# A change to a kernel

A Trainium2 kernel in raw Bass. Each change is traced through the code before it is run; then its result is given, and at the end why.

## The inputs

From the reference program:

~~~python
kernel_name = 'mk_audio_tower_d1_tok_audfeat768_r4_4d8de6'
~~~

The reference program's inputs, by name, type and shape:

~~~text
x: float32 [64, 125, 192]
L0_tok_w: float32 [192, 192]
L0_attn_w_qkv: float32 [192, 576]
L0_attn_b_qkv: float32 [576]
L0_attn_w_l: float32 [12, 12]
L0_attn_b_l: float32 [12]
L0_attn_w_w: float32 [12, 12]
L0_attn_b_w: float32 [12]
L0_attn_w_proj: float32 [192, 192]
L0_attn_b_proj: float32 [192]
L0_ffn_gate_weight: float32 [16, 192]
L0_ffn_Wg: float32 [16, 768, 192]
L0_ffn_Wu: float32 [16, 768, 192]
L0_ffn_Wd: float32 [16, 192, 768]
L0_ffn_Ws_g: float32 [384, 192]
L0_ffn_Ws_u: float32 [384, 192]
L0_ffn_Ws_d: float32 [192, 384]
~~~

## The kernel

This version passes the check below. Parts that the changes do not touch are left out, as marked.

~~~python
from contextlib import ExitStack, contextmanager
import concourse.bass as bass
from concourse import mybir
ALU = mybir.AluOpType
ACT = mybir.ActivationFunctionType
AX = mybir.AxisListType
F32 = mybir.dt.float32
F32R = mybir.dt.float32r
BF16 = mybir.dt.bfloat16
I32 = mybir.dt.int32
U32 = mybir.dt.uint32
BATCH, FRAMES, C = 64, 125, 192
POOL = 2
WIN = (FRAMES - POOL) // POOL + 1
HEADS = 12
HD = C // HEADS
EXPERTS = 16
F_EXP = 4 * C
F_SH = F_EXP // 2
TOKENS = BATCH * WIN
TOP_K = 2
CAP = -(-TOKENS * TOP_K // EXPERTS)
LN_EPS = 1e-5
KC = 2
HC = C // KC
SEQS = 2
TT = SEQS * WIN
TILES = TOKENS // TT
HALF = HEADS // 2
PAIRS = HEADS // 2
SECOND = 64
SP_ = SECOND + WIN
ROW = C + EXPERTS
GROUP = 4
GT = GROUP * TT
GROUPS = TILES // GROUP
FC_SH = F_SH // 128
FC_EXP = F_EXP // 128
MAIN = 128
REM = C - MAIN
VR = 2 * WIN + 1
CONSTS = 4
IDS_GROUP = 6
LO_DVE = 4
SPLIT_GROUP = 7
IN_PIECES, DOWN_PIECES = 4, 2
SLOTS = CAP // GROUP
HI = CAP // 16
LO = 16
SEARCH = 15
PER_GROUP = 3
SEARCH_GROUPS = SEARCH // PER_GROUP
ROUTE_GROUP, HOT_GROUP = SEARCH_GROUPS, SEARCH_GROUPS + 1
SPREAD = GROUPS
TABLE_STEPS = 3 * SPREAD + 3
LEAD, LOOP_FROM, LOOP_TO, LAST = -3, 4, 28, TILES + 3
def count_ge(eng, sem, value):
    if isinstance(value, int) and value <= 0:
        return
    eng.wait_ge(sem, value)
def live(i, off):
    return not isinstance(i, int) or 0 <= i + off < TILES
def upto(t, off):
    if isinstance(t, int):
        return min(t + off + 1, TILES)
    return t + (off + 1)
@contextmanager
def by_two(eng, start, end):
    with eng.Fori(0, (end - start) // 2) as half:
        yield half * 2 + start
def pipeline(eng, body):
    for i in range(LEAD, LOOP_FROM):
        body(i, i % 2)
    with by_two(eng, LOOP_FROM, LOOP_TO) as r:
        body(r, 0)
        body(r + 1, 1)
    for i in range(LOOP_TO, LAST):
        body(i, i % 2)
def audio_tower(nc, xT, xp, w_tok, w_qkv, b_qkv, w_l, b_l, w_w, b_w, w_proj, b_proj,
                w_gate, w_main, w_rem, wd, wsg, wsu, wsd, out):
    out_rows = out.rearrange("b n c -> (b n) c")
    rows_dram = nc.dram_tensor("rows_scratch", (TOKENS, ROW), F32, kind="Internal").ap()
    score_dram = nc.dram_tensor("score_scratch", (EXPERTS, TOKENS), F32, kind="Internal").ap()
    ids_dram = nc.dram_tensor("ids_scratch", (EXPERTS, CAP), I32, kind="Internal").ap()
    with ExitStack() as ctx:
        ctx.enter_context(nc.allow_non_contiguous_dma(reason="layout of small tables"))
        def sb(name, shape, dt=F32, scope=ctx):
            return scope.enter_context(nc.sbuf_tensor(name, shape, dt))
        def sem(name):
            return ctx.enter_context(nc.semaphore(name))
        def sems(name, n=2):
            return [sem(f"{name}{i}") for i in range(n)]
        bank = [ctx.enter_context(nc.psum_tensor(f"bank{i}", [128, 512], F32)) for i in range(8)]
# ... lines 94 to 109 left out
        onehot_sum = sb("onehot_sum", [128, 128])
        before = sb("before", [128, 128])
        zeros = sb("zeros", [128, CAP])
        iota_p = sb("iota_p", [TT, 1])
        iota_t = sb("iota_t", [TT, TILES, EXPERTS], BF16)
        score = sb("score", [128, CAP])
        idx_all = sb("idx_all", [SLOTS, EXPERTS, GROUP], I32)
        att = ExitStack()
# ... lines 118 to 155 left out
        above = sb("above", [128, CAP])
        equal = sb("equal", [128, CAP])
        scan = sb("scan", [128, CAP])
        picked = sb("picked", [128, CAP])
        totals = sb("totals", [128, 2])
        room = sb("room", [128, 3])
        act_sh = [sb(f"act_sh{p}", [128, FC_SH, GT]) for p in range(2)]
        silu = [sb(f"silu{p}", [128, GT]) for p in range(2)]
        base = [sb(f"base{p}", [TT, GROUP, C]) for p in range(2)]
        ids = sb("ids", [HI, EXPERTS, LO], I32)
        id_part = sb("id_part", [HI, EXPERTS, LO])
        idx_g = [sb(f"idx_g{p}", [SLOTS, GROUP], I32) for p in range(2)]
        idx_s = [sb(f"idx_s{p}", [SLOTS, GROUP], I32) for p in range(2)]
        xg = [sb(f"xg{p}", [SLOTS, GROUP, ROW]) for p in range(2)]
# ... lines 170 to 172 left out
        act_full = [act_sh[p][:, 0, :] for p in range(2)]
        TE = TILES * EXPERTS
        hot = ExitStack()
        pos_i = sb("pos_i", [TT, TE], I32, hot)
        pos_j = sb("pos_j", [TT, TE], I32, hot)
        pos_hi = sb("pos_hi", [TT, TE], BF16, hot)
        pos_lo = sb("pos_lo", [TT, TE], BF16, hot)
        hot_hi = sb("hot_hi", [TT, HI, TE], BF16, hot)
        hot_id = sb("hot_id", [TT, 2, LO, TE], BF16, hot)
        hot.close()
        w_hi = [sb(f"w_hi{p}", [128, 2, 2, F_EXP], F32R) for p in range(2)]
        w_lo = [sb(f"w_lo{p}", [128, 2, 2, F_EXP], F32R) for p in range(2)]
# ... lines 185 to 196 left out
        ps_g, ps_u, ps_y, ps_x = bank[0:2], bank[2:4], bank[4:6], bank[6:8]
# ... lines 198 to 203 left out
        const_pool = sem("const_pool")
# ... lines 205 to 262 left out
        route_seq = sem("route_seq")
# ... lines 264 to 266 left out
        sel_mm = sem("sel_mm")
        pos_ready = sem("pos_ready")
        posT_mm = sem("posT_mm")
        hot_lo_ready = sem("hot_lo_ready")
        hot_tile_ready = sem("hot_tile_ready")
        hot_ready = sem("hot_ready")
        ids_mm = sem("ids_mm")
        ids_ready = sem("ids_ready")
        ids_stored = sem("ids_stored")
        idx_loaded = sem("idx_loaded")
        idx_g_ready = sem("idx_g_ready")
        idx_s_ready = sem("idx_s_ready")
        gathered = sems("gathered")
# ... lines 280 to 298 left out
                     (("sp", nc.sync), ("pool", nc.gpsimd), ("pe", nc.tensor), ("dve", nc.vector))}
        def attention_over(eng):
            for s in (hn2T_ready, row_ready, gate_tanh, score_ready, prob_ready, hn2_ready, oT_ready,
                      o_ready, oT_mm, o_mm, r_mm, sct_mm, gate_mm, pt_mm, v_mm, vs0_ready, vs1_ready, ks0_ready,
                      ks1_ready, probT_ready, rstd2_ready, exp_done, hn2T_mm):
                eng.wait_ge(s, TILES)
            for s in row_stored:
                eng.wait_ge(s, 32 * (TILES // 2))
        def scale_values(eng, p, s):
            shape = [VR, PAIRS, HEADS, HD]
            return eng.tensor_tensor(
                vs[p][:, s, 0:PAIRS, :].rearrange("p j (g d) -> p j g d", d=HD),
                v_sb[p][:, s, :].rearrange("p (g d) -> p g d", d=HD).unsqueeze(1).to_broadcast(shape),
                mix_out[:].unsqueeze(3).to_broadcast(shape), ALU.mult)
        def stored_of(t, p, off):
            if isinstance(t, int):
                return 32 * ((t + off - p) // 2 + 1)
            return 16 * t + 16 * (off - p + 2)
        def apart(eng):
            eng.sem_inc(own_waits[eng.engine], 1)
        block = ctx.enter_context(nc.Block())
        @block.sync
        def _(sp):
            def load_x(t, p):
                count_ge(sp, dT_ready, upto(t, -2))
                apart(sp)
                count_ge(sp, pool_seq, 5 * upto(t, -2))
                apart(sp)
                sp.dma_start(xT_in[p][:], xT[t]).then_inc(x_loaded[p], 16)
                sp.dma_start(xp_in[p][:], xp[t]).then_inc(x_loaded[p], 16)
# ... lines 329 to 342 left out
            def load_ffn():
                sp.dma_start(w_gate_sb[:], w_gate.rearrange(halves, k=KC)).then_inc(ffn_loaded, 16)
                sp.dma_start(wsg_sb[:], wsg.rearrange(halves, k=KC)).then_inc(ffn_loaded, 16)
                sp.dma_start(wsu_sb[:], wsu.rearrange(halves, k=KC)).then_inc(ffn_loaded, 16)
                sp.dma_start(wsd_sb[:], wsd.rearrange("(f p) n -> p f n", p=128)).then_inc(ffn_loaded, 16)
            def load_in(e):
                sp.dma_start(raw_in[:, :, 0, :], w_main[e]).then_inc(in_loaded, 16)
                sp.dma_start(raw_in[0:REM, :, 1, :], w_rem[e]).then_inc(in_loaded, 16)
                sp.dma_start(raw_in[REM:2 * REM, :, 1, :], w_rem[e]).then_inc(in_loaded, 16)
            def load_down(e):
                sp.dma_start(raw_down[:], wd[e]).then_inc(down_loaded, 16)
            def load_scores(c):
                for p in range(2):
                    sp.wait_ge(row_stored[p], 32 * (GROUP * (c + 1) // 2))
                sp.dma_start(score[c * EXPERTS:(c + 1) * EXPERTS, :],
                             score_dram[:, c * CAP:(c + 1) * CAP]).then_inc(score_loaded, 16)
            def step(i, par):
                if live(i, -3):
# ... lines 361 to 378 left out
            def store_base(g, p):
                sp.wait_ge(sh_base, 2 * g + 2)
                apart(sp)
                sp.dma_start(out_rows[bass.ds(g * GT, GT), :].rearrange("(j p) c -> p j c", p=TT),
                             base[p][:]).then_inc(base_stored[p], 16)
            with by_two(sp, 0, IDS_GROUP) as g:
                store_base(g, 0)
                store_base(g + 1, 1)
            sp.wait_ge(ids_ready, 1)
            sp.dma_start(ids_dram.rearrange("e (h l) -> h e l", l=LO), ids[:]).then_inc(ids_stored, 16)
            sp.wait_ge(ids_stored, 16)
            sp.dma_start(idx_all[:], ids_dram.rearrange("e (p j) -> p e j", j=GROUP)).then_inc(idx_loaded, 16)
            for g in range(IDS_GROUP, GROUPS):
                store_base(g, g % 2)
            def next_expert(e):
                sp.wait_ge(w_lo_ready, IN_PIECES * e)
                apart(sp)
                load_in(e)
                sp.wait_ge(down_lo_ready, DOWN_PIECES * e)
                apart(sp)
                load_down(e)
# ... lines 400 to 405 left out
        def _(pool):
            def routing_tables(n):
                pool.wait_ge(const_pool, CONSTS + n)
                if n < 2:
                    pool.memset((onehot_sum, before)[n][:], 0.0).then_inc(const_pool, 1)
                elif n < 1 + 2 * SPREAD:
                    pool.affine_select(out=onehot_sum[:], in_=onehot_sum[:], compare_op=ALU.not_equal, fill=1.0,
                                       base=(n - 1 - SPREAD) * EXPERTS, pattern=[[-1, 128]],
                                       channel_multiplier=1).then_inc(const_pool, 1)
                elif n < 3 * SPREAD:
                    pool.affine_select(out=before[:], in_=before[:], compare_op=ALU.not_equal, fill=1.0,
                                       base=(n - 2 * SPREAD) * EXPERTS, pattern=[[-1, 128]],
                                       channel_multiplier=1).then_inc(const_pool, 1)
                elif n == 3 * SPREAD:
                    pool.memset(zeros[:], 0.0).then_inc(const_pool, 1)
                elif n == 3 * SPREAD + 1:
                    pool.iota(iota_p[:], [[0, 1]], base=0, channel_multiplier=1,
                              allow_small_or_imprecise_dtypes=True).then_inc(const_pool, 1)
                else:
                    pool.iota(iota_t[:], [[1, TILES], [0, EXPERTS]], base=0, channel_multiplier=0,
                              allow_small_or_imprecise_dtypes=True).then_inc(const_pool, 1)
            pool.memset(ident[:], 0.0).then_inc(const_pool, 1)
            pool.memset(minus_half[:], -0.5).then_inc(const_pool, 1)
            pool.memset(probT_both[:], 1.0).then_inc(const_pool, 1)
            pool.wait_ge(const_pool, 3)
            pool.affine_select(out=ident[:], in_=ident[:], compare_op=ALU.not_equal, fill=1.0,
                               base=0, pattern=[[-1, 128]], channel_multiplier=1).then_inc(const_pool, 1)
            def step(i, par):
                if live(i, -2):
# ... lines 435 to 445 left out
                if live(i, 1):
# ... lines 447 to 451 left out
                    pool.tensor_tensor(ks[p][0:HC, 1], kT[p][:, 1, :].unsqueeze(1).to_broadcast([HC, HEADS, TT]),
                                       mix_in[:, 1, :].unsqueeze(2).to_broadcast([HC, HEADS, TT]),
                                       ALU.mult).then_inc(ks1_ready, 1)
                if live(i, 2):
                    t, p = i + 2, par
# ... lines 457 to 462 left out
                        routing_tables(n)
            pipeline(pool, step)
            attention_over(pool)
            pool.wait_ge(const_pool, CONSTS + TABLE_STEPS)
            for l in range(LO - LO_DVE):
                pool.wait_ge(hot_lo_ready, l + 1)
                pool.tensor_tensor(hot_id[:, 0, l, :], hot_id[:, 0, l, :], iota_t[:].rearrange("p t e -> p (t e)"),
                                   ALU.mult).then_inc(hot_tile_ready, 1)
            def gather(e, p):
                count_ge(pool, gathered[p], 32 * e - 32 * p)
                apart(pool)
                pool.tensor_copy(idx_g[p][:], idx_all[:, bass.ds(e, 1), :].rearrange("p a j -> p (a j)")
                                 ).then_inc(idx_g_ready, 1)
                count_ge(pool, xgT_mm, e - 1)
                count_ge(pool, top_ready, e - 1)
                pool.wait_ge(idx_g_ready, e + 1)
                apart(pool)
                for j in range(GROUP):
                    pool.indirect_dma_start(out=xg[p][:, j, :], out_offset=None, in_=rows_dram,
                                            in_offset=bass.IndirectOffsetOnAxis(
                                                ap=idx_g[p][:, j:j + 1].bitcast(U32), axis=0)
                                            ).then_inc(gathered[p], 16)
            def scatter(e, p):
# ... lines 486 to 492 left out
                for j in range(GROUP):
                    pool.indirect_dma_start(out=out_rows, out_offset=bass.IndirectOffsetOnAxis(
                        ap=idx_s[p][:, j:j + 1].bitcast(U32), axis=0),
                        in_=yo[p][:, j, :], in_offset=None, compute_op=ALU.add).then_inc(scattered, 16)
            pool.wait_ge(idx_loaded, 16)
            gather(0, 0)
            gather(1, 1)
            for s in base_stored:
                pool.wait_ge(s, 16 * (GROUPS // 2))
            def turn(e, p):
                gather(e + 1, 1 - p)
                scatter(e - 1, 1 - p)
# ... lines 505 to 512 left out
        def _(act):
            for k in range(KC):
                act.dma_start(mix_in[:, k, :], w_l[k * HALF:(k + 1) * HALF, :].unsqueeze(1)
                              .to_broadcast([HALF, HD, HEADS])).then_inc(mix_in_loaded, 16)
            act.dma_start(bl_row[HC:HC + 1, :], b_l).then_inc(mix_in_loaded, 16)
            act.wait_ge(const_pool, CONSTS)
            act.wait_ge(const_dve, 8)
            def exponentials(t, p, b):
                act.wait_ge(max_ready, 2 * upto(t, -1) + (b + 1))
                for g in range(HALF):
                    h = HALF * b + g
                    ins = nc.scalar.activation(prob[p][:, h, :], ps_s[b][0:SP_, g * WIN:(g + 1) * WIN], ACT.Exp,
                                               bias=minus_max[p][:, h:h + 1], accum_out=ssum[p][:, h:h + 1])
                return ins
            def step(i, par):
# ... lines 528 to 548 left out
                if live(i, 1):
# ... lines 550 to 554 left out
                    count_ge(act, s_mm, 2 * upto(t, -2))
                    nc.scalar.mul(qT[p][0:HC], ps_qk[:, 0:2, :], float(HD) ** -0.5).then_inc(q_ready, 1)
                if live(i, -3):
                    t, p = i - 3, (par + 1) % 2
# ... lines 559 to 606 left out
            def shared_silu(n, b):
                act.wait_ge(sh_g_mm, n + 1)
                count_ge(act, sh_act, n - 1)
                nc.scalar.activation(silu[b][:], ps_g[b][:, 0:GT], ACT.Silu).then_inc(sh_silu, 1)
# ... lines 611 to 616 left out
            def split_high(e, p, m):
                act.wait_ge(in_loaded, 48 * e + 48)
                count_ge(act, u_mm, FC_EXP * (e - 1))
                nc.scalar.copy(w_hi[p][:, m], raw_in[:, m]).then_inc(w_hi_ready, 1)
            act.wait_ge(ids_mm, 1)
            split_high(0, 0, 0)
            split_high(0, 0, 1)
            for n in range(FC_SH * SPLIT_GROUP, FC_SH * GROUPS):
                shared_silu(n, n % 2)
            def split_down(e, p):
                act.wait_ge(down_loaded, 16 * e + 16)
                count_ge(act, y_mm, GROUP * (e - 1))
                nc.scalar.copy(w_down[p][:, :, 0, :], raw_down[:]).then_inc(down_hi_ready, 1)
            def x_high(e, p):
                act.wait_ge(xgT_mm, e + 1)
                count_ge(act, u_mm, FC_EXP * (e - 1))
                nc.scalar.copy(x_hi[p][:], ps_x[0][0:MAIN, 0:CAP]).then_inc(x_hi_ready, 1)
                nc.scalar.copy(x_rem[p][0:REM], ps_x[1][0:REM, 0:CAP]).then_inc(x_hi_ready, 1)
            def expert_silu(e, f):
                act.wait_ge(g_mm, FC_EXP * e + (f + 1))
                count_ge(act, act_ready, FC_EXP * e + (f - 1))
                nc.scalar.activation(silu[f % 2][:], ps_g[f % 2][:, 0:CAP], ACT.Silu).then_inc(silu_ready, 1)
            def act_high(e, p, f):
                act.wait_ge(act_ready, FC_EXP * e + (f + 1))
                if f == 0:
                    count_ge(act, y_mm, GROUP * (e - 1))
                nc.scalar.copy(act_hi[p][:, f, :], act_full[f % 2]).then_inc(act_hi_ready, 1)
# ... lines 644 to 675 left out
        def _(dve):
            def loaded_of(t, p):
                return 32 * ((t - p) // 2 + 1) if isinstance(t, int) else 16 * t + 16 * (2 - p)
            def difference(t, p):
                dve.wait_ge(x_loaded[p], loaded_of(t, p))
                count_ge(dve, pool_mm, upto(t, -2))
                dve.tensor_tensor(dT[p][:], xT_in[p][:, :, 0, :], xT_in[p][:, :, 1, :],
                                  ALU.subtract).then_inc(dT_ready, 1)
            def variance(stats, seq, n, var_ready):
                dve.wait_ge(seq, n)
                apart(dve)
                dve.bn_aggr(stats[:, 6:8], stats[:, 0:6]).then_inc(seq, 1)
                dve.wait_ge(seq, n + 1)
                dve.tensor_scalar(stats[:, 8:9], stats[:, 7:8], LN_EPS, None, ALU.add).then_inc(var_ready, 1)
            def normalised(dst, src, stats, rstd):
                return dve.tensor_scalar(dst, src, stats[:, 6:7], rstd[:, 0:1], ALU.subtract, ALU.mult)
            def scaled_keys(t, p):
                if isinstance(t, int) and t < 2:
                    dve.wait_ge(mix_in_loaded, 16 * (KC + 1))
                    dve.tensor_copy(ks[p][HC:HC + 1, 0], bl_row[HC:HC + 1, :].unsqueeze(2)
                                    .to_broadcast([1, HEADS, TT]))
                dve.wait_ge(k_ready, upto(t, 0))
                count_ge(dve, s_mm, 2 * upto(t, -2))
                dve.tensor_tensor(ks[p][0:HC, 0], kT[p][:, 0, :].unsqueeze(1).to_broadcast([HC, HEADS, TT]),
                                  mix_in[:, 0, :].unsqueeze(2).to_broadcast([HC, HEADS, TT]),
                                  ALU.mult).then_inc(ks0_ready, 1)
# ... lines 702 to 706 left out
            def greatest(p, b):
                dve.tensor_reduce(minus_max[p][:, HALF * b:HALF * (b + 1)],
                                  ps_s[b][0:SP_, 0:HALF * WIN].rearrange("p (g m) -> p g m", m=WIN),
                                  AX.X, ALU.max, negate=True).then_inc(max_ready, 1)
# ... lines 711 to 785 left out
            def try_bits(s):
                dve.tensor_tensor(cand[:], thr[:].to_broadcast([128, 3]), bits[:], ALU.bitwise_or
                                  ).then_inc(find_seq, 1)
                dve.wait_ge(find_seq, 7 * s + 5)
                for k, unused in enumerate((above, equal, picked)):
                    dve.tensor_scalar(unused[:], score[:], cand[:, k:k + 1].bitcast(F32), 0.0, ALU.is_ge, ALU.add,
                                      accum_out=count[:, k:k + 1]).then_inc(counted, 1)
            def keep_bits(s):
                dve.wait_ge(count_sum, s + 1)
                dve.tensor_scalar(enough[:], ps_x[0][:, 8:11], float(CAP), None, ALU.is_ge).then_inc(find_seq, 1)
                for k in range(3):
                    dve.wait_ge(find_seq, 7 * s + 6 + k)
                    dve.copy_predicated(thr[:], enough[:, k:k + 1], cand[:, k:k + 1]).then_inc(find_seq, 1)
                dve.tensor_scalar(bits[:], bits[:], 2, None, ALU.logical_shift_right).then_inc(find_seq, 1)
                dve.wait_ge(find_seq, 7 * s + 10)
                dve.engine_nop().then_inc(find_seq, 1)
                dve.wait_ge(find_seq, 7 * s + 11)
            def shared_act(n, b, p, f):
                dve.wait_ge(sh_silu, n + 1)
                dve.wait_ge(sh_u_mm, n + 1)
                dve.tensor_tensor(act_sh[p][:, f, :], silu[b][:], ps_u[b][:, 0:GT], ALU.mult).then_inc(sh_act, 1)
            def shared_out(g, p, half):
                dve.wait_ge(sh_y_mm, 2 * g + half + 1)
                dve.tensor_tensor(base[p][:, 2 * half:2 * half + 2, :],
                                  h_all[:, bass.ds(GROUP * g + 2 * half, 2), :],
                                  ps_y[half][0:TT, 0:2 * C].rearrange("p (j c) -> p j c", c=C),
                                  ALU.add).then_inc(sh_base, 1)
            def free_base(g, p):
                if g >= 2:
                    dve.wait_ge(base_stored[p], 16 * (g // 2))
            def shared_group(g, slot, out_first=0):
                n, p = FC_SH * g, g % 2
                b = n % 2
                if g >= 2:
                    dve.wait_ge(sh_y_mm, 2 * g - 2)
                slot(0)
                slot(1)
                shared_act(n, b, p, 0)
                slot(2)
                slot(3)
                if g > 0:
                    free_base(g - 1, 1 - p)
                    shared_out(g - 1, 1 - p, 0)
                    shared_out(g - 1, 1 - p, 1)
                slot(4)
                slot(5)
                shared_act(n + 1, 1 - b, p, 1)
                slot(6)
                slot(7)
                shared_act(n + 2, b, p, 2)
            for g in range(SEARCH_GROUPS):
                def search(k):
                    if k // 2 < PER_GROUP:
                        (try_bits, keep_bits)[k % 2](PER_GROUP * g + k // 2)
                shared_group(g, search)
            dve.wait_ge(const_pool, CONSTS + TABLE_STEPS)
            thr_f = thr[:].bitcast(F32)
            dve.tensor_scalar(above[:], score[:], thr_f, 0.0, ALU.is_gt, ALU.add,
                              accum_out=totals[:, 0:1]).then_inc(route_seq, 1)
            dve.tensor_scalar(equal[:], score[:], thr_f, 0.0, ALU.is_equal, ALU.add,
                              accum_out=totals[:, 1:2]).then_inc(totals_ready, 1)
            dve.wait_ge(totals_ready, 1)
            dve.tensor_tensor_scan(scan[:], equal[:], zeros[:], 0.0, ALU.add, ALU.add).then_inc(route_seq, 1)
            def route(k):
                if k == 1:
                    dve.wait_ge(eq_mm, 1)
                    dve.tensor_scalar(room[:, 0:1], ps_x[0][:, 1:2], -1.0, float(CAP), ALU.mult, ALU.add
                                      ).then_inc(route_seq, 1)
                    dve.wait_ge(route_seq, 3)
                    dve.tensor_tensor(room[:, 1:2], room[:, 0:1], ps_x[0][:, 3:4],
                                      ALU.subtract).then_inc(route_seq, 1)
                    dve.wait_ge(route_seq, 4)
                    dve.scalar_tensor_tensor(out=equal[:], in0=scan[:], scalar=room[:, 1:2], in1=equal[:],
                                             op0=ALU.is_le, op1=ALU.mult).then_inc(route_seq, 1)
                    dve.wait_ge(route_seq, 5)
                    dve.tensor_tensor(picked[:], above[:], equal[:], ALU.add).then_inc(route_seq, 1)
                    dve.wait_ge(route_seq, 6)
                    dve.tensor_tensor_scan(scan[:], picked[:], zeros[:], 0.0, ALU.add, ALU.add
                                           ).then_inc(route_seq, 1)
                    dve.wait_ge(route_seq, 7)
                    dve.tensor_copy(room[:, 2:3], scan[:, CAP - 1:CAP]).then_inc(sel_total, 1)
                if k == 4:
                    dve.wait_ge(sel_mm, 1)
                    dve.scalar_tensor_tensor(out=above[:], in0=scan[:], scalar=ps_x[0][:, 4:5], in1=picked[:],
                                             op0=ALU.add, op1=ALU.mult).then_inc(pos_ready, 1)
                if k == 6:
                    dve.wait_ge(posT_mm, 1)
                    dve.tensor_scalar(pos_i[:].rearrange("p (c j e) -> p j c e", j=GROUP, e=EXPERTS),
                                      ps_x[1][0:TT, :].rearrange("p (j c e) -> p j c e", j=GROUP, e=EXPERTS),
                                      -1.0, None, ALU.add).then_inc(route_seq, 1)
                    dve.wait_ge(route_seq, 8)
                    dve.tensor_scalar(pos_j[:], pos_i[:], 4, None, ALU.arith_shift_right).then_inc(route_seq, 1)
                    dve.tensor_scalar(pos_i[:], pos_i[:], LO - 1, None, ALU.bitwise_and).then_inc(route_seq, 1)
                if k == 7:
                    dve.wait_ge(route_seq, 10)
                    dve.tensor_copy(pos_hi[:], pos_j[:]).then_inc(route_seq, 1)
                    dve.tensor_copy(pos_lo[:], pos_i[:]).then_inc(route_seq, 1)
            shared_group(ROUTE_GROUP, route)
            dve.wait_ge(route_seq, 12)
            def one_hot(k):
                for l in range(2 * k, 2 * k + 2):
                    dve.tensor_scalar(hot_id[:, 0, l, :], pos_lo[:], float(l), None,
                                      ALU.is_equal).then_inc(hot_lo_ready, 1)
                    dve.tensor_scalar(hot_id[:, 1, l, :], pos_lo[:], float(l), iota_p[:, 0:1],
                                      ALU.is_equal, ALU.mult)
                for h in range(4 * k, min(4 * k + 4, HI)):
                    ins = dve.tensor_scalar(hot_hi[:, h, :], pos_hi[:], float(h), None, ALU.is_equal)
                ins.then_inc(hot_ready, 1)
                for l in range(max(2 * k, LO - LO_DVE), 2 * k + 2):
                    dve.wait_ge(hot_lo_ready, l + 1)
                    dve.tensor_tensor(hot_id[:, 0, l, :], hot_id[:, 0, l, :], iota_t[:].rearrange("p t e -> p (t e)"),
                                      ALU.mult).then_inc(hot_tile_ready, 1)
            shared_group(HOT_GROUP, one_hot)
            dve.wait_ge(ids_mm, 1)
            ids_view = ps_x[0][0:HI, :].rearrange("p (e a l) -> p e a l", a=2, l=LO)
            dve.tensor_scalar(id_part[:], ids_view[:, :, 0, :], float(TT), None, ALU.mult).then_inc(route_seq, 1)
            dve.wait_ge(route_seq, 13)
            dve.tensor_tensor(ids[:], id_part[:], ids_view[:, :, 1, :], ALU.add).then_inc(ids_ready, 1)
            def split_low(e, p, piece):
                if piece < 4:
                    m, half = divmod(piece, 2)
                    dve.wait_ge(w_hi_ready, 2 * e + (m + 1))
                    count_ge(dve, u_mm, FC_EXP * (e - 1))
                    dve.tensor_tensor(w_lo[p][:, m, half, :], raw_in[:, m, half, :],
                                      w_hi[p][:, m, half, :].bitcast(F32), ALU.subtract).then_inc(w_lo_ready, 1)
                else:
                    rows = slice(3 * (piece - 4), 3 * (piece - 3))
                    dve.wait_ge(down_hi_ready, e + 1)
                    count_ge(dve, y_mm, GROUP * (e - 1))
                    dve.tensor_tensor(w_down[p][:, rows, 1, :], raw_down[:, rows, :],
                                      w_down[p][:, rows, 0, :].bitcast(F32), ALU.subtract
                                      ).then_inc(down_lo_ready, 1)
            def first_weights(k):
                if k % 2 == 1:
                    split_low(0, 0, k // 2)
            def nothing(k):
                pass
            shared_group(SPLIT_GROUP, first_weights)
# ... lines 924 to 928 left out
            def x_low(e, p):
                dve.wait_ge(x_hi_ready, 2 * e + 2)
                count_ge(dve, u_mm, FC_EXP * (e - 1))
                dve.tensor_tensor(x_lo[p][:], ps_x[0][0:MAIN, 0:CAP], x_hi[p][:].bitcast(F32),
                                  ALU.subtract).then_inc(x_lo_ready, 1)
                dve.tensor_tensor(x_rem[p][REM:2 * REM], ps_x[1][0:REM, 0:CAP], x_rem[p][0:REM].bitcast(F32),
                                  ALU.subtract).then_inc(x_lo_ready, 1)
            def take_scores(e, p):
                dve.wait_ge(gathered[p], 32 * e - 32 * p + 64)
                count_ge(dve, yo_ready, GROUP * (e - 1))
                dve.tensor_copy(top[p][:], xg[p][:, :, bass.ds(e + C, 1)].rearrange("p j a -> p (j a)")
                                ).then_inc(top_ready, 1)
            def expert_out(e, p, j):
                if j == 0:
                    count_ge(dve, scattered, 64 * (e - 1))
                    dve.wait_ge(top_ready, e + 1)
                dve.wait_ge(y_mm, GROUP * e + (j + 1))
                count_ge(dve, yo_ready, GROUP * e + j)
                y = ps_y[j % 2][0:SLOTS]
                dve.tensor_scalar(scaled[:], y[:, 0:C], top[p][:, j:j + 1], None, ALU.mult).then_inc(scaled_ready, 1)
                dve.wait_ge(scaled_ready, GROUP * e + (j + 1))
                dve.scalar_tensor_tensor(out=yo[p][:, j, :], in0=y[:, C:2 * C], scalar=top[p][:, j:j + 1],
                                         in1=scaled[:], op0=ALU.mult, op1=ALU.add).then_inc(yo_ready, 1)
            def expert_act(e, f):
                dve.wait_ge(silu_ready, FC_EXP * e + (f + 1))
                dve.wait_ge(u_mm, FC_EXP * e + (f + 1))
                count_ge(dve, act_lo_ready, FC_EXP * e + (f - 1))
                dve.tensor_tensor(act_full[f % 2], silu[f % 2][:], ps_u[f % 2][:, 0:CAP],
                                  ALU.mult).then_inc(act_ready, 1)
            def act_low(e, p, f):
                dve.wait_ge(act_hi_ready, FC_EXP * e + (f + 1))
                if f == 0:
                    count_ge(dve, y_mm, GROUP * (e - 1))
                dve.tensor_tensor(act_lo[p][:, f, :], act_full[f % 2], act_hi[p][:, f, :].bitcast(F32),
                                  ALU.subtract).then_inc(act_lo_ready, 1)
            def expert(e, p, first=False, last=False):
                def weights(piece):
                    if not last:
                        split_low(e + 1, 1 - p, piece)
                def rows_out(j):
                    if not first:
                        expert_out(e - 1, 1 - p, j)
# ... lines 971 to 1006 left out
        def _(pe):
# ... lines 1008 to 1010 left out
            def product(out, pairs, sync=None):
                for n, (lhsT, rhs) in enumerate(pairs):
                    ins = nc.tensor.matmul(out, lhsT, rhs, start=(n == 0), stop=(n == len(pairs) - 1))
                return ins
# ... lines 1015 to 1141 left out
            def shared_in(g, n, b, f, w, banks, done):
                cols = slice(f * 128, (f + 1) * 128)
                count_ge(pe, sh_act, n - 1)
                product(banks[b][:, 0:GT], [(w[:, k, cols], hn2T[:, k, bass.ds(g * GT, GT)])
                                            for k in range(KC)]).then_inc(done, 1)
            def shared_down(g, p, half):
                pe.wait_ge(sh_act, FC_SH * g + FC_SH)
                count_ge(pe, sh_base, 2 * g + half - 1)
                for j in range(2 * half, 2 * half + 2):
                    ins = product(ps_y[half][0:TT, (j % 2) * C:(j % 2 + 1) * C],
                                  [(act_sh[p][:, f, j * TT:(j + 1) * TT], wsd_sb[:, f, :]) for f in range(FC_SH)])
                ins.then_inc(sh_y_mm, 1)
            def shared_group(g, slot):
                n, p = FC_SH * g, g % 2
                b = n % 2
                shared_in(g, n, b, 0, wsg_sb, ps_g, sh_g_mm)
                slot(0)
                shared_in(g, n, b, 0, wsu_sb, ps_u, sh_u_mm)
                slot(1)
                if g > 0:
                    shared_down(g - 1, 1 - p, 0)
                slot(2)
                if g > 0:
                    shared_down(g - 1, 1 - p, 1)
                slot(3)
                shared_in(g, n + 1, 1 - b, 1, wsg_sb, ps_g, sh_g_mm)
                slot(4)
                shared_in(g, n + 1, 1 - b, 1, wsu_sb, ps_u, sh_u_mm)
                slot(5)
                shared_in(g, n + 2, b, 2, wsg_sb, ps_g, sh_g_mm)
                slot(6)
                shared_in(g, n + 2, b, 2, wsu_sb, ps_u, sh_u_mm)
                slot(7)
            for g in range(SEARCH_GROUPS):
                def search(k):
                    n = PER_GROUP * g + k // 2
                    if k % 2 == 1 and k // 2 < PER_GROUP:
                        if n == 0:
                            pe.wait_ge(const_pool, CONSTS + TABLE_STEPS)
                        pe.wait_ge(counted, 3 * n + 3)
                        nc.tensor.matmul(ps_x[0][:, 8:11], onehot_sum[:], count[:], start=True,
                                         stop=True).then_inc(count_sum, 1)
                shared_group(g, search)
            def route(k):
                if k == 0:
                    pe.wait_ge(totals_ready, 1)
                    pe.wait_ge(route_seq, 1)
                    nc.tensor.matmul(ps_x[0][:, 1:3], onehot_sum[:], totals[:], start=True, stop=True)
                    nc.tensor.matmul(ps_x[0][:, 3:4], before[:], totals[:, 1:2], start=True,
                                     stop=True).then_inc(eq_mm, 1)
                if k == 2:
                    pe.wait_ge(sel_total, 1)
                    nc.tensor.matmul(ps_x[0][:, 4:5], before[:], room[:, 2:3], start=True,
                                     stop=True).then_inc(sel_mm, 1)
                if k == 4:
                    pe.wait_ge(pos_ready, 1)
                    for j in range(GROUP):
                        ins = nc.tensor.transpose(ps_x[1][0:TT, j * 128:(j + 1) * 128],
                                                  above[:, j * TT:(j + 1) * TT], ident[:])
                    ins.then_inc(posT_mm, 1)
            def nothing(k):
                pass
            shared_group(ROUTE_GROUP, route)
            shared_group(HOT_GROUP, nothing)
            pe.wait_ge(hot_ready, 8)
            pe.wait_ge(hot_tile_ready, LO)
            for e in range(EXPERTS):
                for t in range(TILES):
                    te = t * EXPERTS + e
                    ins = nc.tensor.matmul(ps_x[0][0:HI, e * 2 * LO:(e + 1) * 2 * LO], hot_hi[:, :, te],
                                           hot_id[:, :, :, te].rearrange("p a l -> p (a l)"),
                                           start=(t == 0), stop=(t == TILES - 1))
            ins.then_inc(ids_mm, 1)
            shared_group(SPLIT_GROUP, nothing)
            shared_down(7, 1, 0)
            shared_down(7, 1, 1)
            def turn_in(e, p):
                pe.wait_ge(gathered[p], 32 * e - 32 * p + 64)
                count_ge(pe, x_lo_ready, 2 * e)
                for k, cols in ((0, slice(0, MAIN)), (1, slice(MAIN, C))):
                    for j in range(GROUP):
                        ins = nc.tensor.transpose(ps_x[k][0:cols.stop - cols.start, j * SLOTS:(j + 1) * SLOTS],
                                                  xg[p][:, j, cols], ident[0:SLOTS, 0:SLOTS])
                ins.then_inc(xgT_mm, 1)
            def expert_in(e, p, f):
                cols = slice(f * 128, (f + 1) * 128)
                count_ge(pe, act_ready, FC_EXP * e + (f - 1))
                for m, (banks, done) in enumerate(((ps_g, g_mm), (ps_u, u_mm))):
                    if f == 0:
                        pe.wait_ge(w_lo_ready, IN_PIECES * e + 2 * (m + 1))
                    product(banks[f % 2][:, 0:CAP], [
                        (w_hi[p][:, m, 0, cols], x_hi[p][:]), (w_hi[p][:, m, 0, cols], x_lo[p][:]),
                        (w_lo[p][:, m, 0, cols], x_hi[p][:]), (w_hi[p][:, m, 1, cols], x_rem[p][:]),
                        (w_lo[p][:, m, 1, cols], x_rem[p][:])]).then_inc(done, 1)
# ... lines 1236 to 1256 left out
                    turn_in(e + 1, 1 - p)
                expert_in(e, p, 4)
                expert_in(e, p, 5)
            pe.wait_ge(ids_ready, 1)
            turn_in(0, 0)
            pe.wait_ge(sh_base, 2 * GROUPS)
            pe.wait_ge(sh_act, FC_SH * GROUPS)
# ... lines 1264 to 1271 left out
def kernel(x, L0_tok_w, L0_attn_w_qkv, L0_attn_b_qkv, L0_attn_w_l, L0_attn_b_l, L0_attn_w_w, L0_attn_b_w,
# ... lines 1273 to 1302 left out
    for name, a in arrays.items():
        feeds[f"in_{name}"] = np.ascontiguousarray(a)
        args.append(nc.dram_tensor(f"in_{name}", feeds[f"in_{name}"].shape, F32, kind="ExternalInput").ap())
    args.append(nc.dram_tensor("out_h", (BATCH, WIN, C), F32, kind="ExternalOutput").ap())
# ... lines 1307 to 1310 left out
~~~

## The check

Each version is built for the chip and then run in the instruction-level simulator with its race detector on. The run must end, and the outputs must be finite and agree with the reference within bounds. A version can fail by a data race, a semaphore race, a deadlock, NaN or inf, wrong values, a read of memory that it has not written, or a refusal by the build. The simulator fills memory that was never written with NaN and refuses most reads of bytes that still belong to an earlier tile.

## Change 1, to the kernel above

~~~diff
--- before.py
+++ after.py
@@ -9,6 +9,7 @@
 BF16 = mybir.dt.bfloat16
 I32 = mybir.dt.int32
 U32 = mybir.dt.uint32
+U16 = mybir.dt.uint16
 BATCH, FRAMES, C = 64, 125, 192
 POOL = 2
 WIN = (FRAMES - POOL) // POOL + 1
@@ -41,18 +42,20 @@
 VR = 2 * WIN + 1
 CONSTS = 4
 IDS_GROUP = 6
-LO_DVE = 4
 SPLIT_GROUP = 7
 IN_PIECES, DOWN_PIECES = 4, 2
 SLOTS = CAP // GROUP
 HI = CAP // 16
 LO = 16
+QUADS = 4
+HROWS = 32
+QE = EXPERTS // QUADS
 SEARCH = 15
 PER_GROUP = 3
 SEARCH_GROUPS = SEARCH // PER_GROUP
 ROUTE_GROUP, HOT_GROUP = SEARCH_GROUPS, SEARCH_GROUPS + 1
 SPREAD = GROUPS
-TABLE_STEPS = 3 * SPREAD + 3
+TABLE_STEPS = 3 * SPREAD + 1 + 5 + 2 * QUADS
 LEAD, LOOP_FROM, LOOP_TO, LAST = -3, 4, 28, TILES + 3
 def count_ge(eng, sem, value):
     if isinstance(value, int) and value <= 0:
@@ -81,7 +84,6 @@
     out_rows = out.rearrange("b n c -> (b n) c")
     rows_dram = nc.dram_tensor("rows_scratch", (TOKENS, ROW), F32, kind="Internal").ap()
     score_dram = nc.dram_tensor("score_scratch", (EXPERTS, TOKENS), F32, kind="Internal").ap()
-    ids_dram = nc.dram_tensor("ids_scratch", (EXPERTS, CAP), I32, kind="Internal").ap()
     with ExitStack() as ctx:
         ctx.enter_context(nc.allow_non_contiguous_dma(reason="layout of small tables"))
         def sb(name, shape, dt=F32, scope=ctx):
@@ -110,8 +112,10 @@
         onehot_sum = sb("onehot_sum", [128, 128])
         before = sb("before", [128, 128])
         zeros = sb("zeros", [128, CAP])
-        iota_p = sb("iota_p", [TT, 1])
-        iota_t = sb("iota_t", [TT, TILES, EXPERTS], BF16)
+        same_row = sb("same_row", [128, QUADS, SLOTS])
+        rows_above = sb("rows_above", [128, SLOTS])
+        carry = sb("carry", [128, QE, LO])
+        row_ids = sb("row_ids", [128, QUADS, QE, LO])
         score = sb("score", [128, CAP])
         idx_all = sb("idx_all", [SLOTS, EXPERTS, GROUP], I32)
         att = ExitStack()
@@ -162,8 +166,6 @@
         act_sh = [sb(f"act_sh{p}", [128, FC_SH, GT]) for p in range(2)]
         silu = [sb(f"silu{p}", [128, GT]) for p in range(2)]
         base = [sb(f"base{p}", [TT, GROUP, C]) for p in range(2)]
-        ids = sb("ids", [HI, EXPERTS, LO], I32)
-        id_part = sb("id_part", [HI, EXPERTS, LO])
         idx_g = [sb(f"idx_g{p}", [SLOTS, GROUP], I32) for p in range(2)]
         idx_s = [sb(f"idx_s{p}", [SLOTS, GROUP], I32) for p in range(2)]
         xg = [sb(f"xg{p}", [SLOTS, GROUP, ROW]) for p in range(2)]
@@ -173,12 +175,11 @@
         act_full = [act_sh[p][:, 0, :] for p in range(2)]
         TE = TILES * EXPERTS
         hot = ExitStack()
-        pos_i = sb("pos_i", [TT, TE], I32, hot)
-        pos_j = sb("pos_j", [TT, TE], I32, hot)
-        pos_hi = sb("pos_hi", [TT, TE], BF16, hot)
-        pos_lo = sb("pos_lo", [TT, TE], BF16, hot)
-        hot_hi = sb("hot_hi", [TT, HI, TE], BF16, hot)
-        hot_id = sb("hot_id", [TT, 2, LO, TE], BF16, hot)
+        pos = sb("pos", [TT, TE], U16, hot)
+        pos_hi = sb("pos_hi", [TT, TE], U16, hot)
+        pos_lo = sb("pos_lo", [TT, TE], U16, hot)
+        hot_hi = sb("hot_hi", [TT, HROWS, TE], BF16, hot)
+        hot_lo = sb("hot_lo", [TT, LO, TE], BF16, hot)
         hot.close()
         w_hi = [sb(f"w_hi{p}", [128, 2, 2, F_EXP], F32R) for p in range(2)]
         w_lo = [sb(f"w_lo{p}", [128, 2, 2, F_EXP], F32R) for p in range(2)]
@@ -267,13 +268,11 @@
         sel_mm = sem("sel_mm")
         pos_ready = sem("pos_ready")
         posT_mm = sem("posT_mm")
-        hot_lo_ready = sem("hot_lo_ready")
-        hot_tile_ready = sem("hot_tile_ready")
         hot_ready = sem("hot_ready")
-        ids_mm = sem("ids_mm")
-        ids_ready = sem("ids_ready")
-        ids_stored = sem("ids_stored")
-        idx_loaded = sem("idx_loaded")
+        hist_mm = sem("hist_mm")
+        row_ids_ready = sem("row_ids_ready")
+        idx_mm = sem("idx_mm")
+        idx_ready = sem("idx_ready")
         idx_g_ready = sem("idx_g_ready")
         idx_s_ready = sem("idx_s_ready")
         gathered = sems("gathered")
@@ -384,10 +383,6 @@
             with by_two(sp, 0, IDS_GROUP) as g:
                 store_base(g, 0)
                 store_base(g + 1, 1)
-            sp.wait_ge(ids_ready, 1)
-            sp.dma_start(ids_dram.rearrange("e (h l) -> h e l", l=LO), ids[:]).then_inc(ids_stored, 16)
-            sp.wait_ge(ids_stored, 16)
-            sp.dma_start(idx_all[:], ids_dram.rearrange("e (p j) -> p e j", j=GROUP)).then_inc(idx_loaded, 16)
             for g in range(IDS_GROUP, GROUPS):
                 store_base(g, g % 2)
             def next_expert(e):
@@ -418,12 +413,31 @@
                                        channel_multiplier=1).then_inc(const_pool, 1)
                 elif n == 3 * SPREAD:
                     pool.memset(zeros[:], 0.0).then_inc(const_pool, 1)
-                elif n == 3 * SPREAD + 1:
-                    pool.iota(iota_p[:], [[0, 1]], base=0, channel_multiplier=1,
-                              allow_small_or_imprecise_dtypes=True).then_inc(const_pool, 1)
                 else:
-                    pool.iota(iota_t[:], [[1, TILES], [0, EXPERTS]], base=0, channel_multiplier=0,
-                              allow_small_or_imprecise_dtypes=True).then_inc(const_pool, 1)
+                    compaction_tables(n - 3 * SPREAD - 1)
+            def compaction_tables(n):
+                if n == 0:
+                    pool.memset(row_ids[:], 0.0).then_inc(const_pool, 1)
+                elif n == 1:
+                    pool.memset(carry[:], 1.0).then_inc(const_pool, 1)
+                elif n == 2:
+                    pool.memset(carry[:, :, 0:1], 0.0).then_inc(const_pool, 1)
+                elif n == 3:
+                    pool.memset(same_row[:], 0.0).then_inc(const_pool, 1)
+                elif n == 4:
+                    pool.memset(rows_above[:], 1.0).then_inc(const_pool, 1)
+                elif n < 5 + QUADS:
+                    rows = slice(HROWS * (n - 5), HROWS * (n - 4))
+                    for q in range(QUADS):
+                        block = same_row[rows, q, HI * q:HI * (q + 1)]
+                        ins = pool.affine_select(out=block, in_=block, compare_op=ALU.not_equal, fill=1.0, base=0,
+                                                 pattern=[[-1, HI]], channel_multiplier=1)
+                    ins.then_inc(const_pool, 1)
+                else:
+                    rows = slice(HROWS * (n - 5 - QUADS), HROWS * (n - 4 - QUADS))
+                    block = rows_above[rows, :].rearrange("p (q h) -> p q h", h=HI)
+                    pool.affine_select(out=block, in_=block, compare_op=ALU.is_ge, fill=0.0, base=-1,
+                                       pattern=[[0, QUADS], [1, HI]], channel_multiplier=-1).then_inc(const_pool, 1)
             pool.memset(ident[:], 0.0).then_inc(const_pool, 1)
             pool.memset(minus_half[:], -0.5).then_inc(const_pool, 1)
             pool.memset(probT_both[:], 1.0).then_inc(const_pool, 1)
@@ -463,11 +477,6 @@
                         routing_tables(n)
             pipeline(pool, step)
             attention_over(pool)
-            pool.wait_ge(const_pool, CONSTS + TABLE_STEPS)
-            for l in range(LO - LO_DVE):
-                pool.wait_ge(hot_lo_ready, l + 1)
-                pool.tensor_tensor(hot_id[:, 0, l, :], hot_id[:, 0, l, :], iota_t[:].rearrange("p t e -> p (t e)"),
-                                   ALU.mult).then_inc(hot_tile_ready, 1)
             def gather(e, p):
                 count_ge(pool, gathered[p], 32 * e - 32 * p)
                 apart(pool)
@@ -494,7 +503,7 @@
                     pool.indirect_dma_start(out=out_rows, out_offset=bass.IndirectOffsetOnAxis(
                         ap=idx_s[p][:, j:j + 1].bitcast(U32), axis=0),
                         in_=yo[p][:, j, :], in_offset=None, compute_op=ALU.add).then_inc(scattered, 16)
-            pool.wait_ge(idx_loaded, 16)
+            pool.wait_ge(idx_ready, 1)
             gather(0, 0)
             gather(1, 1)
             for s in base_stored:
@@ -618,7 +627,7 @@
                 act.wait_ge(in_loaded, 48 * e + 48)
                 count_ge(act, u_mm, FC_EXP * (e - 1))
                 nc.scalar.copy(w_hi[p][:, m], raw_in[:, m]).then_inc(w_hi_ready, 1)
-            act.wait_ge(ids_mm, 1)
+            act.wait_ge(hist_mm, 1)
             split_high(0, 0, 0)
             split_high(0, 0, 1)
             for n in range(FC_SH * SPLIT_GROUP, FC_SH * GROUPS):
@@ -866,41 +875,29 @@
                     dve.tensor_copy(room[:, 2:3], scan[:, CAP - 1:CAP]).then_inc(sel_total, 1)
                 if k == 4:
                     dve.wait_ge(sel_mm, 1)
-                    dve.scalar_tensor_tensor(out=above[:], in0=scan[:], scalar=ps_x[0][:, 4:5], in1=picked[:],
-                                             op0=ALU.add, op1=ALU.mult).then_inc(pos_ready, 1)
+                    dve.tensor_scalar(above[:], scan[:], ps_x[0][:, 4:5], None, ALU.add).then_inc(pos_ready, 1)
                 if k == 6:
                     dve.wait_ge(posT_mm, 1)
-                    dve.tensor_scalar(pos_i[:].rearrange("p (c j e) -> p j c e", j=GROUP, e=EXPERTS),
-                                      ps_x[1][0:TT, :].rearrange("p (j c e) -> p j c e", j=GROUP, e=EXPERTS),
-                                      -1.0, None, ALU.add).then_inc(route_seq, 1)
+                    dve.tensor_copy(pos[:], ps_x[1][0:TT, :]).then_inc(route_seq, 1)
                     dve.wait_ge(route_seq, 8)
-                    dve.tensor_scalar(pos_j[:], pos_i[:], 4, None, ALU.arith_shift_right).then_inc(route_seq, 1)
-                    dve.tensor_scalar(pos_i[:], pos_i[:], LO - 1, None, ALU.bitwise_and).then_inc(route_seq, 1)
-                if k == 7:
-                    dve.wait_ge(route_seq, 10)
-                    dve.tensor_copy(pos_hi[:], pos_j[:]).then_inc(route_seq, 1)
-                    dve.tensor_copy(pos_lo[:], pos_i[:]).then_inc(route_seq, 1)
+                    dve.tensor_scalar(pos_hi[:], pos[:], 4, None, ALU.logical_shift_right).then_inc(route_seq, 1)
+                    dve.tensor_scalar(pos_lo[:], pos[:], LO - 1, None, ALU.bitwise_and).then_inc(route_seq, 1)
             shared_group(ROUTE_GROUP, route)
-            dve.wait_ge(route_seq, 12)
+            dve.wait_ge(route_seq, 10)
             def one_hot(k):
                 for l in range(2 * k, 2 * k + 2):
-                    dve.tensor_scalar(hot_id[:, 0, l, :], pos_lo[:], float(l), None,
-                                      ALU.is_equal).then_inc(hot_lo_ready, 1)
-                    dve.tensor_scalar(hot_id[:, 1, l, :], pos_lo[:], float(l), iota_p[:, 0:1],
-                                      ALU.is_equal, ALU.mult)
-                for h in range(4 * k, min(4 * k + 4, HI)):
+                    dve.tensor_scalar(hot_lo[:, l, :], pos_lo[:], float(l), None, ALU.is_equal)
+                for h in range(4 * k, 4 * k + 4):
                     ins = dve.tensor_scalar(hot_hi[:, h, :], pos_hi[:], float(h), None, ALU.is_equal)
                 ins.then_inc(hot_ready, 1)
-                for l in range(max(2 * k, LO - LO_DVE), 2 * k + 2):
-                    dve.wait_ge(hot_lo_ready, l + 1)
-                    dve.tensor_tensor(hot_id[:, 0, l, :], hot_id[:, 0, l, :], iota_t[:].rearrange("p t e -> p (t e)"),
-                                      ALU.mult).then_inc(hot_tile_ready, 1)
             shared_group(HOT_GROUP, one_hot)
-            dve.wait_ge(ids_mm, 1)
-            ids_view = ps_x[0][0:HI, :].rearrange("p (e a l) -> p e a l", a=2, l=LO)
-            dve.tensor_scalar(id_part[:], ids_view[:, :, 0, :], float(TT), None, ALU.mult).then_inc(route_seq, 1)
-            dve.wait_ge(route_seq, 13)
-            dve.tensor_tensor(ids[:], id_part[:], ids_view[:, :, 1, :], ALU.add).then_inc(ids_ready, 1)
+            dve.wait_ge(hist_mm, 1)
+            for q in range(QUADS):
+                rows, at = slice(HROWS * q, HROWS * (q + 1)), slice(QE * LO * q, QE * LO * (q + 1))
+                ins = dve.tensor_tensor_scan(row_ids[rows, q].rearrange("p g l -> p (g l)"),
+                                             carry[rows].rearrange("p g l -> p (g l)"), ps_x[0][rows, at], 0.0,
+                                             ALU.mult, ALU.add)
+            ins.then_inc(row_ids_ready, 1)
             def split_low(e, p, piece):
                 if piece < 4:
                     m, half = divmod(piece, 2)
@@ -916,6 +913,10 @@
                                       w_down[p][:, rows, 0, :].bitcast(F32), ALU.subtract
                                       ).then_inc(down_lo_ready, 1)
             def first_weights(k):
+                if k == 0:
+                    dve.wait_ge(idx_mm, 1)
+                    dve.tensor_copy(idx_all[:].rearrange("p e j -> p (e j)"),
+                                    ps_x[0][0:SLOTS, 256:256 + EXPERTS * GROUP]).then_inc(idx_ready, 1)
                 if k % 2 == 1:
                     split_low(0, 0, k // 2)
             def nothing(k):
@@ -1204,15 +1205,24 @@
             shared_group(ROUTE_GROUP, route)
             shared_group(HOT_GROUP, nothing)
             pe.wait_ge(hot_ready, 8)
-            pe.wait_ge(hot_tile_ready, LO)
-            for e in range(EXPERTS):
+            hist = ps_x[0][:, 0:QUADS * QE * LO].rearrange("p (a g l) -> p g a l", a=QUADS, l=LO)
+            high = hot_hi[:].rearrange("p h (t a g) -> p t g a h", a=QUADS, g=QE)
+            low = hot_lo[:].rearrange("p l (t a g) -> p t g a l", a=QUADS, g=QE)
+            for g in range(QE):
                 for t in range(TILES):
-                    te = t * EXPERTS + e
-                    ins = nc.tensor.matmul(ps_x[0][0:HI, e * 2 * LO:(e + 1) * 2 * LO], hot_hi[:, :, te],
-                                           hot_id[:, :, :, te].rearrange("p a l -> p (a l)"),
+                    ins = nc.tensor.matmul(hist[:, g], high[:, t, g], low[:, t, g],
                                            start=(t == 0), stop=(t == TILES - 1))
-            ins.then_inc(ids_mm, 1)
-            shared_group(SPLIT_GROUP, nothing)
+            ins.then_inc(hist_mm, 1)
+            def slot_ids(k):
+                if k == 0:
+                    pe.wait_ge(row_ids_ready, 1)
+                    to = ps_x[0][0:SLOTS, 256:256 + EXPERTS * GROUP].rearrange("p (a g j) -> p a g j", a=QUADS, g=QE)
+                    ins = product(to, [(same_row[:, q, :], row_ids[:, :, :, GROUP * q:GROUP * (q + 1)])
+                                       for q in range(QUADS)]
+                                  + [(rows_above[:], row_ids[:, :, :, LO - 1:LO]
+                                      .to_broadcast([128, QUADS, QE, GROUP]))])
+                    ins.then_inc(idx_mm, 1)
+            shared_group(SPLIT_GROUP, slot_ids)
             shared_down(7, 1, 0)
             shared_down(7, 1, 1)
             def turn_in(e, p):
@@ -1257,7 +1267,7 @@
                     turn_in(e + 1, 1 - p)
                 expert_in(e, p, 4)
                 expert_in(e, p, 5)
-            pe.wait_ge(ids_ready, 1)
+            pe.wait_ge(idx_ready, 1)
             turn_in(0, 0)
             pe.wait_ge(sh_base, 2 * GROUPS)
             pe.wait_ge(sh_act, FC_SH * GROUPS)
~~~

### Trace

**Step 1. The hunks.**
- `U16` is new. `LO_DVE` goes; `QUADS=4`, `HROWS=32`, `QE=4` come. `TABLE_STEPS` goes from 27 to 24+1+5+8=38.
- `ids_dram`, `iota_p`, `iota_t`, `ids` and `id_part` go. `same_row`, `rows_above`, `carry` and `row_ids` come, before `att`.
- The `hot` scope becomes three U16 tables, `hot_hi` with 32 rows, and `hot_lo`.
- Semaphores `hist_mm`, `row_ids_ready`, `idx_mm`, `idx_ready` replace seven others.
- SP loses the id round trip through DRAM. Pool gains `compaction_tables`, loses its multiplies, and waits on `idx_ready`. ACT waits on `hist_mm`.
- DVE: `above` is no longer masked, positions are U16, four scans fill `row_ids`, and a copy fills `idx_all`.
- PE: histogram into `ps_x[0][:, 0:256]`, slot ids into columns 256:320, and `turn_in(0, 0)` behind `idx_ready`.

**Step 2. Constants.** TOKENS=3968, TT=124, TILES=32, CAP=496, SLOTS=124, HI=31, TE=512. Table steps 25..37 call `compaction_tables(0..12)`: 0..4 are memsets, 5..8 take `n < 5 + QUADS`, 9..12 take the else. Each adds exactly one to `const_pool` and waits for `CONSTS + n`, so every select follows its memset. The loop driving `routing_tables(n)` is left out; whether it reaches 38 is not visible.

**Step 3. What do the tables hold?** With the channel index counted from the slice's first partition, `same_row` gets 1 where h=j, j in 0..30, in block q at columns 31q..31q+30. Row 31 stays 0. For `rows_above`, -1 + h - p >= 0 keeps the 1.0, so it is 1 for p<h and 0 for p=31. The largest slices, rows 96:128 and columns 93:124, fit. The four selects in one step write disjoint columns of the same partitions, and each Q7 core takes its instructions in order, so the last increment covers them.

**Step 4. Is the new arithmetic the same list of ids?** `above = scan + ps_x[0][:, 4:5]` is the inclusive count c(t) of picked tokens, 0..496. The id in slot s (from 0) is the number of tokens with c(t) <= s. Slot 0 counts the tokens before the first pick; slot 495 counts those with c<=495. Tokens after the last pick have c=496, 496>>4=31, the spare row 31, which neither table reads. The missing mask is therefore intended.

**Step 5. Tile order.** `pos` copies `ps_x[1]` in order (j c e), without the old rearrangement to (c j e). Does it matter? The histogram sums over all 32 tiles, with e still innermost and no tile number used. The order drops out.

**Step 6. U16 operations.** `tensor_copy` writes integers up to 496, exact, from PSUM to SBUF. The shift and the AND run in raw-bit mode, where the Trainium skill's page on DVE scalar operands and raw-bit mode says a uint16 stream is zero-extended and its low 16 bits are written back. `is_equal` then compares converted values with `float(l)`. `route_seq`: 7 after `route(1)`, 8 after the copy (waited), then 9 and 10; `dve.wait_ge(route_seq, 10)` closes it.

**Step 7. One-hots.** k=0 writes l 0,1 and h 0..3; k=3 writes l 6,7 and h 12..15; k=7 writes l 14,15 and h 28..31. `hot_ready` reaches 8. Its increment sits on the last of six instructions on the FIFO Vector queue, so `hot_lo` is covered as well. No Pool multiply remains to wait for.

**Step 8. Histogram shapes.** `high[:, t, g]` is [124, 4, 32], 128 weight columns with steps 4 and 512. `low[:, t, g]` is [124, 4, 16], 64 columns; `hist[:, g]` is [128, 4, 16], steps 64 and 1. Result row 32a'+h, column 64a+16g+l correlates experts 4a'+g and 4a+g; only a'=a is useful. Scan q reads rows 32q and columns 64q..64q+63, exactly that diagonal. Step 512 is inside the range where fast weight load applies. The two-dimensional weight pattern is the unusual operand; no printed rule forbids it.

**Step 9. Accumulation bits.** Does `start` for g=1 damage g=0? The groups are sequential with disjoint columns. The Trainium skill's PSUM page says the first matmul clears bits and not data, and group 0 is finished. The five-term product starts only after `row_ids_ready`.

**Step 10. Scans.** Each state is carry*state + count; `carry[:, :, 0:1]` is 0, so it restarts at every g. Off-diagonal quadrants of `row_ids` hold the Pool zero, ordered by DVE's wait on `CONSTS + TABLE_STEPS`. One input is PSUM and one SBUF, so the limit of one PSUM tensor input holds. `row_ids_ready` on the fourth scan covers all four through FIFO order.

**Step 11. Slot product.** Output partition 31q+h, column (e, j), receives the within-row prefix at l=4q+j, plus totals at l=15 of the rows above. That is the id of slot 16h+4q+j. The slot placement differs from the old 4p+j; is that an error? Gather and the printed part of scatter index by row id, `top` comes from the gathered rows, and all 496 slots occur once. It is a permutation only. The copy order (a g j) equals (e j), matching `idx_all`. Values below 3968 are exact in fp32.

**Step 12. Bank 6 conflicts.** DVE's earlier reads of it precede `hot_ready`=8. PE's next write there waits for `row_ids_ready`, DVE's copy waits for `idx_mm`, and `turn_in(0, 0)` waits for `idx_ready`. Meanwhile `shared_in` uses banks 0..3.

**Step 13. Overlay.** `pos*` take 3072 bytes, `hot_hi` 32768, `hot_lo` 16384: 52224, against 70656 before. `w_hi[0]` lies over `pos*` and part of `hot_hi`; ACT waits `hist_mm`, which follows all PE reads and, through `hot_ready`, all DVE reads. `w_lo` writes come later still. Storage of `raw_in` is left out; its load must precede group 7, hence it was not inside the larger old region.

**Step 14. Removed waits.** SP's `ids_ready` guarded only the removed store; `store_base` keeps `sh_base`. Pool's old `const_pool` wait protected `iota_t`, now gone. Pool still has `attention_over` and now `idx_ready`.

**Step 15. Can group 7 lock?** DVE needs `sh_y_mm`>=12, supplied by `shared_down(5)` in PE's group 6. PE's first `shared_in` needs `sh_act`>=20, and 21 exist. PE slot 0 needs the scans, which DVE issues before group 7. DVE slot 0 needs `idx_mm`, slot 1 needs ACT's `w_hi_ready`, which needs `hist_mm` and a load already issued. No cycle.

**Step 16. Space.** Before `att`: +1984+496+256+1024, minus about 1028, near +2.7 KiB; after it, -2048 from `ids` and `id_part`. The total cannot be formed.

**Step 17. Weighing.** No fault was found. The riskiest new access is the diagonal read `ps_x[0][rows, at]`, closed by `dve.wait_ge(hist_mm, 1)` and the layout in step 8. Remaining doubt lies in the builder's acceptance of multi-dimensional weights, in space, and in the unseen table loop. The forecast is a pass.

Verdict before the run: it passes the check (chance of passing: 82 in 100).

### Result

The version was refused by the build.

~~~text
AssertionError: matmul: the stationary operand (lhsT) lowers to [[16384, 124], [4, 4], [512, 32]], which must be a [K, M] pattern with exactly one free dimension (got 3 dims including the partition dim); slice or rearrange lhsT so its free dims merge (the compiler back end: "RHS AP can only have one free dimension")
  line 1317, in kernel: audio_tower(nc, *args)
  line 1007, in audio_tower: @block.tensor
  line 1213, in _: ins = nc.tensor.matmul(hist[:, g], high[:, t, g], low[:, t, g],
~~~

## Trying a fix

The build refuses the histogram's stationary operand, `high[:, t, g]`. In the message's pattern, `[16384, 124]` is the partition dimension. `[4, 4]` is `a`, whose neighbours lie QE=4 elements apart inside `(t a g)`; `[512, 32]` is `h`, one TE row apart. With `h` inner, the two merge only if `a` steps 32 times as far as `h`, that is 16384 against the actual 4. The changed `hot_hi` and the `high` view set this off; step 8 noticed the pattern and let it through. This repair stores the 128 weight columns at one step, in the order 32a+h that the scans read. Swapping the view's dimensions would break those quadrants. Therefore the layout of `hot_hi` and its writer change; `low` is a moving operand, and the other stationary operands have one free dimension.

~~~diff
--- before.py
+++ after.py
@@ -179,5 +179,5 @@
         pos_hi = sb("pos_hi", [TT, TE], U16, hot)
         pos_lo = sb("pos_lo", [TT, TE], U16, hot)
-        hot_hi = sb("hot_hi", [TT, HROWS, TE], BF16, hot)
+        hot_hi = sb("hot_hi", [TT, QUADS * HROWS, TILES * QE], BF16, hot)
         hot_lo = sb("hot_lo", [TT, LO, TE], BF16, hot)
         hot.close()
@@ -885,9 +885,11 @@
             shared_group(ROUTE_GROUP, route)
             dve.wait_ge(route_seq, 10)
+            hot_rows = hot_hi[:].rearrange("p (a h) (t g) -> p h a t g", h=HROWS, g=QE)
+            pos_rows = pos_hi[:].rearrange("p (t a g) -> p a t g", a=QUADS, g=QE)
             def one_hot(k):
                 for l in range(2 * k, 2 * k + 2):
                     dve.tensor_scalar(hot_lo[:, l, :], pos_lo[:], float(l), None, ALU.is_equal)
                 for h in range(4 * k, 4 * k + 4):
-                    ins = dve.tensor_scalar(hot_hi[:, h, :], pos_hi[:], float(h), None, ALU.is_equal)
+                    ins = dve.tensor_scalar(hot_rows[:, h], pos_rows, float(h), None, ALU.is_equal)
                 ins.then_inc(hot_ready, 1)
             shared_group(HOT_GROUP, one_hot)
@@ -1207,9 +1209,8 @@
             pe.wait_ge(hot_ready, 8)
             hist = ps_x[0][:, 0:QUADS * QE * LO].rearrange("p (a g l) -> p g a l", a=QUADS, l=LO)
-            high = hot_hi[:].rearrange("p h (t a g) -> p t g a h", a=QUADS, g=QE)
             low = hot_lo[:].rearrange("p l (t a g) -> p t g a l", a=QUADS, g=QE)
             for g in range(QE):
                 for t in range(TILES):
-                    ins = nc.tensor.matmul(hist[:, g], high[:, t, g], low[:, t, g],
+                    ins = nc.tensor.matmul(hist[:, g], hot_hi[:, :, t * QE + g], low[:, t, g],
                                            start=(t == 0), stop=(t == TILES - 1))
             ins.then_inc(hist_mm, 1)
~~~

The weight slice becomes 128 columns at step 128, one free dimension, with column 32a+h as before. `hot_hi` still takes 32768 bytes per partition, and the instruction and semaphore counts stay. The Vector write now has three free dimensions, as the old `pos_i` write had. Remaining risks are faults hidden behind the refusal: the multi-dimensional moving and output patterns, the uint16 operations, and the left-out table loop. A pass is more likely than not. Chance of passing: 77 in 100.

The patched version failed with a data race.

~~~text
RaceCondition: Serialization hazard (Pool instruction with Q7 core 0 reading SBUF partitions 96-111 then Pool instruction with Q7 core 6 reading SBUF partitions 96-111): the earlier instruction is Pool instruction #185 and engine Pool is only synchronized with Pool instructions through #184 when the current instruction issues; two Q7 cores both reading, or both writing, the same 16 SBUF partitions at the same time can corrupt data and hang the Pool engine (seen on trn2 hardware). Make the Pool engine wait for the earlier instruction's completion before it issues the current one.
Earlier instruction:
[cut]
~~~

### A second try, on top of the first

The run shows the first fault gone: the build accepts the weights, and a second fault that the refusal hid now appears. In a Pool compute instruction the cores count from the operand's start partition, so core 0 reading partitions 96-111 means a select on rows 96:128. Each table step first waits for the one before. Synchronization through #184, with #185 outstanding, therefore fits `compaction_tables(12)`, the last `rows_above` select; a step-8 outcome would leave several selects outstanding. Nothing waits for this last increment before the next Pool instruction, likely a left-out attention operation that starts at partition 0 and reaches partitions 96-111 through core 6. The instruction listing is cut. The change's partition slices set this off. This repair waits after the select; waiting after every compaction step also covers the other slices.

~~~diff
--- before.py
+++ after.py
@@ -416,4 +416,5 @@
                 else:
                     compaction_tables(n - 3 * SPREAD - 1)
+                    pool.wait_ge(const_pool, CONSTS + n + 1)
             def compaction_tables(n):
                 if n == 0:
~~~

Each compaction step adds one, so after step n the semaphore reaches `CONSTS + n + 1`; the last wait asks for 42, which is `CONSTS + TABLE_STEPS`. Pool waits only for its own issued work, so no cycle arises, and the following instruction is synchronized through #185. The wait does not cover an attention instruction that runs before a table slice, but the report shows no such pair. A later fault in routing or the histogram may still be hidden. Chance of passing: 77 in 100.

The patched version passed the check.

The pass bears out both causes: the new layout builds, and the added wait cures the Pool hazard for the check; the patched version was not run on a chip. Which left-out instruction met the select remains a guess. `compaction_tables(8)` also works on rows 96:128, but each table step first waits for the one before. Only the wait after the last table step can bear on the report: those after the five memsets and the other selects are precaution, not tested alone, and may add order that nothing needs.

## Why change 1 failed

The first rule is the build's: outside DoubleRow, a matmul's stationary operand must lower to exactly one free dimension, once the free dims that can merge have merged. The old kernel met it with `hot_hi[:, :, te]`, one free dimension over h. The moving operand `low[:, t, g]` has two and is accepted.

The second fault is one of order on Pool. The cores are counted from the operand's start partition, so a slice that starts at partition 96 gives its first 16 partitions to another core than an instruction that starts at partition 0. The Trainium skill's GPSIMD page says that consecutive Pool instructions are no barrier between cores; two cores both reading, or both writing, the same 16 partitions at once are a real hazard on trn2. The old printed table steps all started at partition 0, so each core kept to its own partitions. The row slices of `compaction_tables` ended that.

On a chip. The build refuses this version, so no program exists and nothing reaches a chip.

The trace in hindsight. Step 8 reached the exact place and closed it wrongly. It computed "128 weight columns with steps 4 and 512", called this "the unusual operand", and ended with "no printed rule forbids it", which closes on the absence of a rule. It also tested "Step 512" against the fast-weight-load range as if the operand had one step. That range is for a single step between columns, and 4 and 512 do not form one. The printed code gave a further signal: every other printed stationary operand, such as `hot_hi[:, :, te]` or `w_hi[p][:, m, 0, cols]`, has one free dimension.

Step 17 named "multi-dimensional weights" as remaining doubt but ranked the scan's PSUM read as riskiest.

Step 3 passed over the second fault. Its channel count gives tables with which the patched version passes. But it followed the Q7 cores only among the four selects of one step, which share a start partition. It did not ask which cores the next Pool instruction puts on rows 96:128.

Step 1 miscounted: the new semaphores replace six others (`hot_lo_ready`, `hot_tile_ready`, `ids_mm`, `ids_ready`, `ids_stored`, `idx_loaded`), not seven, which has no bearing on either fault.

To carry over. When a change builds a matmul's lhsT from a rearranged view, write out its free [step, count] pairs and check that they merge into one, outer step equal to inner step times inner count. The moving operand's shape is no guide to the stationary one. When a Pool instruction starts at another partition than an earlier one that may still be running, recount which core serves which partitions. Wait between the two where different cores both read, or both write, the same 16 partitions and nothing else orders them.
